# A change to a kernel

A Trainium2 kernel in raw Bass. Each change is traced through the code before it is run; then its result is given, and at the end why.

## The inputs

The reference program's inputs, by name, type and shape:

~~~text
x: float32 [32, 128, 2048]
cond_128: float32 [32, 128]
fside_S_0: float32 [128]
L0_cond_weight: float32 [128, 32, 9]
L0_cond_c_weight: float32 [128, 128]
L1_cond_W0: float32 [128, 128]
L1_cond_b0: float32 [128]
L1_cond_W1: float32 [128, 128]
L1_cond_b1: float32 [128]
L1_cond_W2: float32 [128, 8]
L1_cond_b2: float32 [8]
L1_cond_weight: float32 [8, 128, 128, 1]
L1_cond_bias_k: float32 [8, 128]
L2_cond_W0: float32 [128, 128]
L2_cond_b0: float32 [128]
L2_cond_W1: float32 [128, 128]
L2_cond_b1: float32 [128]
L2_cond_W2: float32 [128, 8]
L2_cond_b2: float32 [8]
L2_cond_weight: float32 [8, 128, 128, 1]
L2_cond_bias_k: float32 [8, 128]
L3_cond_weight: float32 [128, 32, 9]
L3_cond_c_weight: float32 [128, 128]
~~~

## The kernel

This version passes the check below. Parts that the changes do not touch are left out, as marked.

~~~python
from contextlib import ExitStack
import concourse.bass as bass
from concourse import mybir
F32 = mybir.dt.float32
F32R = mybir.dt.float32r
ALU = mybir.AluOpType
ACT = mybir.ActivationFunctionType
AX = mybir.AxisListType
N, C, L = 32, 128, 2048
G = 4
GC = C // G
TAPS, PAD = 9, 4
PH = C // GC
S = L // PH
BLK = 64
ROWS = S // BLK
ROW = (ROWS + 2) * BLK
PLAIN = 1
SHIFTS = TAPS + PH - 1
TURNS = 3 * SHIFTS
ORDER = [*range(PH, 2 * PH), *range(PH), *range(2 * PH, SHIFTS)]
# ... lines 22 to 27 stand in the diff
RELAY = G * DMA
SQ = 32
RUNS = 4
FINE = 5
ATT = 2 * K
BIAS = 2 * G + 1
MIXED = K + 1
SAMPLES = N // G
PLANED = 2
def conditioned_residual_kernel(nc, x, cond, side, conv0_w, ctx0_w, mix1, mix2, conv3_w, ctx3_w, out):
    ctx = ExitStack()
    with ctx:
        def sb(name, shape, dt=F32):
            return ctx.enter_context(nc.sbuf_tensor(name, shape, dt))
        def sem(name):
            return ctx.enter_context(nc.semaphore(name))
        x_in = [sb(f"x_in{i}", [C, L]) for i in range(2)]
        x_full = [sb(f"x_full{i}", [C, PH, ROW]) for i in range(2)]
        x_hi = [sb(f"x_hi{i}", [C, PH, ROW], F32R) for i in range(2)]
        x_lo = [sb(f"x_lo{i}", [C, PH, ROW], F32R) for i in range(2)]
        y_hi = sb("y_hi", [C, G, S], F32R)
# ... lines 49 to 54 stand in the diff
        taps_hi = [sb(f"taps_hi{l}", [C, SHIFTS, C], F32R) for l in range(2)]
        taps_lo = [sb(f"taps_lo{l}", [C, SHIFTS, C], F32R) for l in range(2)]
        mix1_w = sb("mix1_w", [C, K, C])
        mix2_wT = sb("mix2_wT", [C, K, C])
        mat1 = sb("mat1", [C, C])
        mat2T = sb("mat2T", [C, C])
        acc1 = sb("acc1", [C, C])
        acc2 = sb("acc2", [C, C])
        mat1_hi = sb("mat1_hi", [C, C], F32R)
        mat1_lo = sb("mat1_lo", [C, C], F32R)
        mat2T_parts = sb("mat2T_parts", [C, 2, C], F32R)
        prod_sum = sb("prod_sum", [C, C])
        prod = sb("prod", [C, 2, C], F32R)
        mix_w = [sb(f"mix_w{i}", [C, G, 2, C], F32R) for i in range(2)]
# ... lines 69 to 74 stand in the diff
        own_samples = sb("own_samples", [C, SAMPLES])
        o0, o1 = out_sb[0], out_sb[1]
        mlp_col = sb("mlp_col", [C, N + 5])
        side_col = mlp_col[:, N + 4:N + 5]
        condT = mlp_col[:, 0:N]
        taps_raw = [sb(f"taps_raw{l}", [C, TAPS, GC]) for l in range(2)]
        conv_in = [o0[:, 288 * l:288 * l + GC * TAPS].rearrange("o (c k) -> o c k", k=TAPS) for l in range(2)]
        columns = [o0[:, 576 + C * l:704 + C * l] for l in range(2)]
        of_group = sb("of_group", [C, G])
# ... lines 84 to 87 left out
        mlp_rows = out_planes[0:5, 0, 160:288]
# ... lines 89 to 107 left out
        ps = ctx.enter_context(nc.psum_tensor("ps", [C, 8, 512], F32))
# ... lines 109 to 124 left out
        taps_raw_step = [sem(f"taps_raw_step{l}") for l in range(2)]
# ... lines 126 to 139 left out
        bias_tab_done = sem("bias_tab_done")
# ... lines 141 to 169 left out
        conv0_done = sem("conv0_done")
# ... lines 171 to 176 left out
        prod_summed = sem("prod_summed")
# ... lines 178 to 181 left out
        first_lo = sem("first_lo")
        first_lo_pool = sem("first_lo_pool")
        mix_w_spread = [sem(f"mix_w_spread{i}") for i in range(2)]
        mix_done = sem("mix_done")
# ... lines 186 to 191 stand in the diff
        out_act = sem("out_act")
        out_dve = sem("out_dve")
        out_relaid = sem("out_relaid")
# ... lines 195 to 197 left out
        last_evac = [sem(f"last_evac{h}") for h in range(2)]
# ... lines 199 to 204 left out
        def wait(eng, s, value):
            if not isinstance(value, int) or value > 0:
                eng.wait_ge(s, value)
        class Step:
            def __init__(self, half, parity):
                self.half, self.parity, self.i = half, parity, 2 * half + parity
            def has(self, d):
                return not isinstance(self.half, int) or 0 <= self.i + d < N
            def at(self, i):
                return isinstance(self.half, int) and self.i == i
# ... lines 215 to 220 left out
        def bank(t, d):
            return G * t.par(d)
# ... lines 223 to 232 left out
        def half(h):
            return slice(h * S // 2, (h + 1) * S // 2)
        def rows_half(buf, h):
            return buf.rearrange("c p (a b) -> c p a b", a=ROWS)[:, :, :, h * BLK // 2:(h + 1) * BLK // 2]
        def x_half(buf, h):
            return buf[:, h * L // 2:(h + 1) * L // 2].rearrange("c (b a p) -> c p a b", p=PH, a=ROWS)
        def plain(t, d):
            return isinstance(t.half, int) and (t.i + d < PLAIN or t.i + d == N - 1)
        def home(t, d):
            return slice(1, S + 1) if plain(t, d) else slice(BLK, BLK + S)
        def edges(buf, above=slice(0, PH), below=slice(0, PH)):
            v = buf[:, :, :].rearrange("c p (a b) -> c p a b", b=BLK)
            return ((v[:, above, 0, 1:BLK], v[:, above, ROWS, 0:BLK - 1]),
                    (v[:, below, ROWS + 1, 0:BLK - 1], v[:, below, 1, 1:BLK]))
        def mixed(t, d):
# ... lines 248 to 253 stand in the diff
            return buf.rearrange("c (s p) -> c p s", p=PH) if plain(t, d) else \
                buf.rearrange("c (b a p) -> c p a b", p=PH, a=ROWS)
        def row_order(t, d, buf):
            return buf if plain(t, d) else buf.rearrange("c p (a b) -> c p a b", a=ROWS)
        z_last = (x_hi[0], x_lo[0])
        def z_home(t, d):
            return z_last if t.at(N - 1 - d) else (z_hi, z_lo)
        HALF = S // 2
        last_taps = x_in[0][:, 0:4 * HALF].rearrange("c (h g s) -> c h g s", h=2, g=2)
        last_mid = x_in[1][:, :].rearrange("c (h g s) -> c h g s", h=2, g=G)
        last_out = x_full[0][:, :, :].rearrange("c p s -> c (p s)")[:, 0:L].rearrange("c (h g s) -> c h g s", h=2, g=G)
        def blocks(mid):
            return mid.rearrange("c (p o b) -> c b o p", p=PH, o=SQ // PH)
        def columns_of(mid):
            return mid.rearrange("c (p r j) -> c j p r", p=PH, r=SQ)
        def positions(run):
            return run.rearrange("c (j s p) -> c j p s", s=SQ, p=PH)
# ... lines 271 to 278 stand in the diff
            return mix_w[0][rows(p), :, h, :].bitcast(F32), prod[:, h, :].bitcast(F32)
        def spreads(t, d):
            return RELAY * (t.pair(d) + t.par(d))
        @block.sync
        def _(sp):
            def load_x(t, d):
                b = t.i + d
                if isinstance(b, int) and b - 2 < PLANED:
                    wait(sp, x_lo_done, b - 1)
                else:
                    sp.wait_ge(x_planed, b - 1 - PLANED)
                sp.dma_start(x_in[t.par(d)][:, :], x[b]).then_inc(x_loaded[t.par(d)], DMA)
            def relay_out(t, d, phases=range(PH)):
                b = t.i + d
                sp.wait_ge(out_act, 2 * (b + 1))
# ... lines 294 to 300 stand in the diff
                sp.dma_start(out[b].rearrange("(g o) x -> o g x", g=G), out_sb[t.par(d)][:, :]).then_inc(out_stored[t.par(d)], DMA)
            def spread_first():
                sp.wait_ge(prod_hi_done, 1)
                for p in range(2):
                    sp.dma_start(*first_part(p, 0)).then_inc(first_hi, DMA)
                sp.wait_ge(prod_lo_done, 1)
                for p in range(2):
                    sp.dma_start(*first_part(p, 1)).then_inc(first_lo, DMA)
            def spread_mix_w(t, d):
                b = t.i + d
                sp.wait_ge(prod_hi_done, b + 1)
                sp.wait_ge(prod_lo_done, b + 1)
                wait(sp, mix_done, PH * (b - 1))
                for p in range(PH):
                    sp.dma_start(mix_w[t.par(d)][rows(p), :, :, :].rearrange("o g h z -> o g (h z)").bitcast(F32),
# ... lines 316 to 331 left out
            for l, m in enumerate((mix1, mix2)):
                sp.dma_start(mlp_w[l][0], m[0]).then_inc(hidden_w_in[0], DMA)
            sp.dma_start(mlp_rows[4:5, :], side.rearrange("(a c) -> a c", a=1)).then_inc(mlp_rows_in, DMA)
            for l, m in enumerate((mix1, mix2)):
                sp.dma_start(mlp_w[l][1], m[2]).then_inc(hidden_w_in[1], DMA)
            for l, w in enumerate((ctx0_w, ctx3_w)):
                sp.dma_start(ctx_in[l], w).then_inc(ctx_w_in[l], DMA)
            sp.dma_start(conv_in[1], conv3_w).then_inc(conv_w_in[1], DMA)
            sp.dma_start(mix2_in, mix2[6].rearrange("k o i -> o k i")).then_inc(mix2_arrived, DMA)
            sp.dma_start(mix1_w[:, :, :], mix1[6].rearrange("k o i -> o k i")).then_inc(mix1_arrived, DMA)
            sp.dma_start(x_in[1][:, :], x[1]).then_inc(x_loaded[1], DMA)
# ... lines 343 to 350 left out
            def store_group(h, g):
                if g >= 2:
                    sp.wait_ge(last_runs[h], g + 1)
                else:
                    sp.wait_ge(last_biased[h], g + 1)
# ... lines 356 to 363 left out
            sp.wait_ge(out_stored[0], DMA * (N // 2 - 1))
            sp.wait_ge(woven_stored, 2 * DMA)
            sp.wait_ge(out_stored[1], DMA * (N // 2 - 1 + 2 * G))
        @block.gpsimd
        def _(pool):
            def plane_x(t, d):
# ... lines 370 to 373 left out
                pool.wait_ge(conv0_done, G * (b - 1))
                x = x_full[t.par(d)]
                pool.tensor_copy(row_order(t, d, x[:, :, home(t, d)]), x_order(t, d, x_in[t.par(d)][:, :])).then_inc(x_planed, 1)
                if not plain(t, d):
                    pool.wait_ge(x_planed, b + 1 - PLANED)
                    for o, i in full_edges(x):
                        last = pool.tensor_copy(o, i)
                    last.then_inc(x_full_edged, 1)
            def weave_out(t, d):
                b = t.i + d
                pool.wait_ge(out_relaid, RELAY * (b + 1))
# ... lines 385 to 392 left out
            def first_planes(t, d):
# ... lines 394 to 396 left out
                for h in range(2):
# ... lines 398 to 402 left out
                    last = pool.tensor_copy(rows_half(x_full[t.par(d)][:, :, home(t, d)], h), x_half(x_in[t.par(d)], h))
                last.then_inc(x_planed, 1)
                pool.wait_ge(x_planed, 1)
                for o, i in full_edges(x_full[t.par(d)]):
                    last = pool.tensor_copy(o, i)
                last.then_inc(x_full_edged, 1)
# ... lines 409 to 419 left out
            for w in (taps_hi[0], taps_lo[0]):
                pool.memset(w[:, 0:PH - 1, :].bitcast(F32), 0.0).then_inc(taps_zeroed[0], 1)
                pool.memset(w[:, TAPS:SHIFTS, :].bitcast(F32), 0.0).then_inc(taps_zeroed[0], 1)
            for buf in x_hi + x_lo + [z_hi, z_lo]:
                pool.memset(buf[:, :, 0:S + 2:S + 1].bitcast(F32), 0.0).then_inc(halo_done, 1)
# ... lines 425 to 437 left out
            def end_rows(i):
                pool.wait_ge(conv0_done, G * (i + 1))
                for buf in (x_hi[i % 2], x_lo[i % 2]):
                    pool.memset(buf[:, :, S + 1:S + 2].bitcast(F32), 0.0).then_inc(plain_ends, 1)
                if i == N - 3:
                    pool.memset(x_full[i % 2][:, :, S + 1:S + 2], 0.0).then_inc(plain_ends, 1)
            def store_woven(h):
                pool.wait_ge(halves_woven, h + 1)
                pool.dma_start(out[N - 2, :, h * L // 2:(h + 1) * L // 2].rearrange("(g o) x -> o g x", g=G),
# ... lines 447 to 464 stand in the diff
                b, p = t.i + d, t.par(d)
                act.wait_ge(x_planed, b + 1 - PLANED)
                act.wait_ge(conv0_done, G * (b - 1))
                act.activation(x_hi[p][:, :, home(t, d)], x_full[p][:, :, home(t, d)], ACT.Copy).then_inc(x_hi_done, 1)
                if not plain(t, d):
                    act.wait_ge(x_hi_done, b + 1)
                    for o, i in split_edges(t, d, x_hi[p]):
                        last = act.activation(o, i.bitcast(F32), ACT.Copy)
                    last.then_inc(x_hi_edged, 1)
            def edges_low_x(t, d):
                b, p = t.i + d, t.par(d)
                act.wait_ge(x_lo_done, b + 1)
                for o, i in split_edges(t, d, x_lo[p]):
                    last = act.activation(o, i.bitcast(F32), ACT.Copy)
# ... lines 479 to 488 stand in the diff
            def high_x1():
                act.wait_ge(x1_planed, 2)
                act.activation(x_hi[1][:, :, BLK:BLK + S], x_full[1][:, :, BLK:BLK + S], ACT.Copy).then_inc(x_hi_done, 1)
                act.wait_ge(x_hi_done, 2)
                for o, i in edges(x_hi[1]):
                    last = act.activation(o, i.bitcast(F32), ACT.Copy)
                last.then_inc(x_hi_edged, 1)
            def high_y(t):
                b = t.i
                for g in range(G):
                    act.wait_ge(conv0_done, G * b + g + 1)
                    act.activation(y_hi[:, g, :], ps[:, bank(t, 0) + g, :], ACT.Identity,
                                   bias=bias_tab[:, b, g:g + 1]).then_inc(y_hi_done, 1)
            def high_z(t):
                b = t.i
                if t.at(0):
                    act.wait_ge(bias_tab_done, 3)
                for h in range(2):
                    act.wait_ge(mix_done, PH * b + 2 * h + 2)
                    k = bank(t, 0) + 2 * h
                    act.activation(z_home(t, 0)[0][:, 2 * h:2 * h + 2, home(t, 0)], ps[:, k:k + 2, :], ACT.Identity,
                                   bias=bias_tab[:, b, 2 * G:BIAS]).then_inc(z_hi_done, 1)
            def evac_out(t, d):
                b = t.i + d
                wait(act, out_relaid, RELAY * b)
                for g in range(2):
                    act.wait_ge(conv3_done, G * b + g + 1)
                    act.activation(out_taps[:, g, :], ps[:, bank(t, d) + g, :], ACT.Identity,
                                   bias=bias_tab[:, b, G + g:G + g + 1]).then_inc(out_act, 1)
            def taps_high(l, p):
                act.wait_ge(taps_zeroed[l], 4)
# ... lines 520 to 525 stand in the diff
            def gelus(m):
                act.wait_ge(hidden_psum, m + 1)
                act.wait_ge(mlp_cols_done, 1)
                for l in range(2):
                    o, h = hid[l][m], ps[:, 6, 64 + 32 * (2 * m + l):96 + 32 * (2 * m + l)]
                    if m == 1:
                        o = o.rearrange("c (a n) -> c a n", a=G)
                        h = h.rearrange("c (a n) -> c a n", a=1).to_broadcast([C, G, N])
                    act.activation(o, h, ACT.Gelu, bias=mlp_b[l][m]).then_inc(hidden_done, 1)
            def mix2_transposed(h):
                act.wait_ge(mix2T_psum, h + 1)
                act.activation(mix2_wT[:, 4 * h:4 * h + 4, :].rearrange("i k o -> i (k o)"), ps[:, 4 + h, :],
                               ACT.Copy).then_inc(mix2T_done, 1)
            def high_mats(t, d):
                b = t.i + d
                act.wait_ge(prod_done, G * b)
                for n, (hi, mat) in enumerate(((mat1_hi[:, :], mat1), (mat2T_parts[:, 0, :], mat2T))):
                    act.wait_ge(mats_step, 2 * K * b + 2 * (K - 1) + n + 1)
                    act.activation(hi, mat[:, :], ACT.Copy).then_inc(mats_hi_done, 1)
            def one(t):
                if fine(t, 1):
                    high_mats(t, 1)
                if t.has(0):
                    high_y(t)
# ... lines 550 to 555 stand in the diff
                    evac_out(t, -1)
                    if t.at(1):
                        high_z(t)
                    if not plain(t, 1):
# ... lines 560 to 562 left out
                    if not plain(t, 0):
                        edges_z(t)
            def relay_last():
                act.wait_ge(out_act, 2 * (N - 1))
# ... lines 567 to 583 stand in the diff
                    act.wait_ge(out_relaid, RELAY * (N - 1))
                    act.wait_ge(out_stored[0], DMA * (N // 2 - 1))
                act.activation(x_half(out_sb[0], h), rows_half(out_planes[:, :, :], h), ACT.Copy).then_inc(halves_woven, 1)
            def product_out(t, d):
                act.wait_ge(prod_lo_done, t.i + d)
                act.wait_ge(prod_done, G * (t.i + d + 1))
                act.activation(prod_sum[:, :], prod_at(t, d)[:, 0, :], ACT.Copy).then_inc(prod_summed, 1)
# ... lines 591 to 595 left out
                       .then_inc(mlp_rows_in, DMA)
            act.wait_ge(ident_step, 3)
            act.activation(soft[0:1, 56:57], ones[0:1, 0:1], ACT.Gelu).then_inc(gelu_tables, 1)
            act.wait_ge(fold_done, 1)
# ... lines 600 to 607 stand in the diff
                act.activation(own_samples[rows(r), :], ident[rows(r), at:at + SAMPLES], ACT.Copy).then_inc(own_done, 1)
            act.wait_ge(condT_psum, 1)
            act.activation(condT, ps[:, 6, 0:N], ACT.Copy).then_inc(condT_done, 1)
            for p in range(PH):
                taps_high(0, p)
            act.wait_ge(mlp_cols_psum, 1)
            act.activation(mlp_col[:, N:N + 5], ps[:, 6, N:N + 5], ACT.Copy).then_inc(mlp_cols_done, 1)
# ... lines 615 to 618 left out
            for l in range(2):
                act.activation(att_exp[:, l, :], ps[:, 6, 192 + K * l:192 + K * l + K], ACT.Exp,
                               bias=att_max[l], accum_out=att_sum[:, l:l + 1]).then_inc(exp_done, 1)
            act.wait_ge(ctxT_psum, 2)
            for l in range(2):
                act.activation(ctxT[l], ps[:, 7, 128 * l:128 * l + 128], ACT.Copy).then_inc(ctxT_done, 1)
# ... lines 625 to 627 left out
            act.activation(agg[:, :], ps[:, 6, 320:320 + N], ACT.Copy).then_inc(agg_done, 1)
# ... lines 629 to 631 left out
            for l in range(2):
                act.activation(bias_tab[:, :, G * l:G * l + G],
                               ps[:, 7, 128 * l:128 * l + 128].rearrange("c (g n) -> c n g", g=G), ACT.Copy)\
                   .then_inc(bias_tab_done, 1)
# ... lines 636 to 638 left out
            act.activation(bias_tab[:, 0:N, 2 * G], ps[:, 5, 0:N], ACT.Copy).then_inc(bias_tab_done, 1)
            act.wait_ge(bias_tab_done, 3)
# ... lines 641 to 647 left out
            for t in ALL[1:N]:
                one(t)
            relay_last()
            evac_last(0)
# ... lines 652 to 658 stand in the diff
        @block.vector
        def _(dve):
            def low_x(t, d):
                b, p = t.i + d, t.par(d)
                dve.wait_ge(x_hi_done, b + 1)
                dve.tensor_tensor(out=x_lo[p][:, :, home(t, d)], in0=x_full[p][:, :, home(t, d)],
                                  in1=x_hi[p][:, :, home(t, d)].bitcast(F32), op=ALU.subtract).then_inc(x_lo_done, 1)
            def low_direct(b, s, p, done=False):
                last = dve.tensor_tensor(out=x_lo[b][:, p, 1 + s.start:1 + s.stop], in0=planes(x_in[b], s)[:, p, :],
                                         in1=x_hi[b][:, p, 1 + s.start:1 + s.stop].bitcast(F32), op=ALU.subtract)
                if done:
                    last.then_inc(x_lo_done, 1)
# ... lines 671 to 678 left out
            def low_z(t):
                b = t.i
                for h in range(2):
                    dve.wait_ge(z_hi_done, 2 * b + h + 1)
                    k = bank(t, 0) + 2 * h
                    dve.scalar_tensor_tensor(out=z_home(t, 0)[1][:, 2 * h:2 * h + 2, home(t, 0)], in0=ps[:, k:k + 2, :],
                                             scalar=bias_tab[:, b, 2 * G:BIAS],
                                             in1=z_home(t, 0)[0][:, 2 * h:2 * h + 2, home(t, 0)].bitcast(F32),
                                             op0=ALU.add, op1=ALU.subtract).then_inc(z_lo_done, 1)
            def evac_out(t, d):
                b = t.i + d
                wait(dve, out_relaid, RELAY * b)
                for g in range(2, G):
                    dve.wait_ge(conv3_done, G * b + g + 1)
                    dve.tensor_scalar(out_taps[:, g, :], ps[:, bank(t, d) + g, :],
                                      bias_tab[:, b, G + g:G + g + 1], None, ALU.add).then_inc(out_dve, 1)
            def mix_matrices(t, d, steps=range(K)):
                b = t.i + d
                wait(dve, prod_done, G * b)
                for k in steps:
                    if t.at(-d):
                        dve.wait_ge(mix2T_done, 1 + k // 4)
                    for l, (w, mat, acc) in enumerate(((mix1_w, mat1, acc1), (mix2_wT, mat2T, acc2))):
# ... lines 702 to 709 left out
                        dve.scalar_tensor_tensor(out=o, in0=inputs[0], scalar=att_tab[:, b, K * l + k:K * l + k + 1],
                                                 in1=inputs[1], op0=ALU.mult, op1=ALU.add).then_inc(mats_step, 1)
# ... lines 712 to 719 left out
            def split_product(t, d):
# ... lines 721 to 729 left out
                if not t.at(1 - d):
                    dve.tensor_reduce(out=prod_sum[:, :], in_=prod_at(t, d).rearrange("m r (h z) -> m z h r", z=C), axis=AX.XY,
                                      op=ALU.add).then_inc(prod_summed, 1)
                dve.wait_ge(prod_summed, b + 1)
# ... lines 734 to 738 left out
            def turn_taps(l):
                dve.wait_ge(conv_w_in[l], DMA)
                dve.transpose(taps_raw[l][:, :, :], conv_in[l].rearrange("o c t -> o t c")).then_inc(taps_raw_step[l], 1)
                dve.wait_ge(fold_done, 1)
                dve.wait_ge(taps_raw_step[l], 1)
                dve.tensor_tensor(out=taps_raw[l][:, PAD, :], in0=taps_raw[l][:, PAD, :], in1=fold[:, :], op=ALU.add)\
                   .then_inc(taps_raw_step[l], 1)
            def taps_low(l, p):
                dve.wait_ge(taps_hi_done[l], p + 1)
                dve.tensor_tensor(out=phase_columns(taps_lo, l, p), in0=taps_raw[l][:, :, :],
                                  in1=phase_columns(taps_hi, l, p).bitcast(F32), op=ALU.subtract)\
                   .then_inc(taps_lo_done[l], 1)
            def one(t):
                if t.has(1):
# ... lines 753 to 755 left out
                if t.has(0):
                    low_y(t)
                if t.has(1):
                    split_product(t, 1)
# ... lines 760 to 765 stand in the diff
                    evac_out(t, -1)
# ... lines 767 to 772 stand in the diff
                        if g >= 2:
                            dve.wait_ge(last_evac[h], g - 1)
                        else:
                            dve.wait_ge(last_conv_done[h], g + 1)
                        taps = last_taps[:, h, g - 2, :] if g >= 2 else ps[:, last_bank(h) + g, 0:HALF]
                        dve.transpose(blocks(last_mid[:, h, g, :]), taps).then_inc(last_turned[h], 1)
                    for g in pair:
                        dve.wait_ge(last_turned[h], g + 1)
# ... lines 781 to 790 stand in the diff
                mix_matrices(t, 1)
                evac_out(t, -1)
                low_x(t, 1)
                low_z(t)
                split_product(t, 1)
            def ctx_columns(l):
                dve.scalar_tensor_tensor(
                    out=ctx_cols[l],
                    in0=ps[:, 7, 256 + N * l:256 + N * l + N].rearrange("c (a n) -> c a n", a=1).to_broadcast([C, G, N]),
                    scalar=side_col,
                    in1=of_group[:, :].rearrange("c (g a) -> c g a", a=1).to_broadcast([C, G, N]),
                    op0=ALU.add, op1=ALU.mult).then_inc(ctx_cols_done, 1)
# ... lines 803 to 806 left out
            dve.tensor_reduce(out=of_group[:, :], in_=ident[:, :].rearrange("c (g o) -> c g o", g=G), axis=AX.X,
                              op=ALU.add).then_inc(of_group_done, 1)
            for w in (taps_hi[1], taps_lo[1]):
                dve.memset(w[:, 0:PH - 1, :].bitcast(F32), 0.0).then_inc(taps_zeroed[1], 1)
                dve.memset(w[:, TAPS:SHIFTS, :].bitcast(F32), 0.0).then_inc(taps_zeroed[1], 1)
            turn_taps(0)
            dve.wait_ge(halo_done, HALOS)
            for h in range(2):
                dve.wait_ge(x0_halves[h], DMA)
                last = dve.tensor_copy(x_hi[0][:, :, 1 + half(h).start:1 + half(h).stop], planes(x_in[0], half(h)))
            last.then_inc(x_hi_done, 1)
# ... lines 818 to 864 left out
            dve.wait_ge(bias_tab_done, 3)
# ... lines 866 to 880 left out
        def _(pe):
            def conv_turns(first_bank, l, hi, lo, done, turns, step):
                for n in turns:
                    k, d = n // SHIFTS, ORDER[n % SHIFTS]
                    w, a = ((taps_hi[l], hi), (taps_lo[l], hi), (taps_hi[l], lo))[k]
                    c = step * (d // PH)
                    for g in range(G):
                        tile = pe.matmul(ps[:, first_bank + g, :], w[rows(g), d, :],
# ... lines 889 to 910 stand in the diff
                hi, lo, full = x_hi[t.par(0)], x_lo[t.par(0)], x_full[t.par(0)]
                step = 1 if plain(t, 0) else BLK
                near, far = WHOLE[:PH], WHOLE[PH:]
                pe.wait_ge(x_hi_done, b + 1)
                if t.at(N - 1):
# ... lines 916 to 935 stand in the diff
                    pe.wait_ge(x_hi_done, b + 1)
                    wait(pe, out_act, 2 * (b - 1))
                    wait(pe, out_dve, 2 * (b - 1))
                for low in (False, True):
                    part = [n for n in turns if (n >= 2 * SHIFTS) == low]
# ... lines 941 to 945 left out
                    conv_turns(bank(t, 0), 0, *x, conv0_done, inside, 1 if plain(t, 0) else BLK)
                    if across:
                        if t.at(PLAIN):
                            pe.wait_ge(far_zeroed, FAR)
                        pe.wait_ge(x_lo_edged if low else x_hi_edged, b + 1 - PLAIN)
                        conv_turns(bank(t, 0), 0, *x, conv0_done, across, BLK)
            def conv3(t, d, turns=range(TURNS)):
                b = t.i + d
                if turns[0] == 0:
                    pe.wait_ge(z_lo_done, 2 * (b + 1))
                    if not plain(t, d):
                        if t.at(PLAIN - d):
                            pe.wait_ge(far_zeroed, FAR)
                        pe.wait_ge(z_edged, b + 1 - PLAIN)
                    if t.at(1):
                        pe.wait_ge(taps_hi_done[1], PH)
                    if t.at(1) or t.at(2):
                        pe.wait_ge(prod_summed, b + 2)
                conv_turns(bank(t, d), 1, z_hi, z_lo, conv3_done, turns, 1 if plain(t, d) else BLK)
            def last_conv(h):
# ... lines 966 to 977 stand in the diff
                                         a[rows(g), d % PH, s:s + HALF], start=(n == 0), stop=(n == TURNS - 1))
                        if n == TURNS - 1:
                            tile.then_inc(last_conv_done[h], 1)
            def product(t, d):
                b = t.i + d
                pe.wait_ge(mats_step, 2 * K * (b + 1))
                at = prod_at(t, d)
                if t.at(-d) or t.at(1 - d):
                    if t.at(1 - d):
                        pe.wait_ge(z_lo_done, 1)
                    pe.matmul(at[:, 0, :], mat1[:, :], mat2T[:, :], start=True, stop=True).then_inc(prod_done, G)
                elif not fine(t, d):
                    if t.at(2 - d):
                        pe.wait_ge(z_lo_done, 2 * b)
                    else:
                        pe.wait_ge(y_lo_done, G * b)
                    for r in range(G):
                        pe.matmul(at[:, r, :], mat1[rows(r), :], mat2T[rows(r), :], start=True, stop=True)\
                          .then_inc(prod_done, 1)
                else:
                    pe.wait_ge(mats_lo_done, 2 * (b - FINE + 1))
                    pe.wait_ge(y_lo_done, G * b)
                    for n, w in enumerate((mat1_hi, mat1_lo)):
                        for r in range(G):
                            part = pe.matmul(at[:, r, :], w[rows(r), :], mat2T_parts[rows(r), :, :].rearrange("m h z -> m (h z)"),
                                             start=(n == 0), stop=(n == 1))
                            if n == 1:
                                part.then_inc(prod_done, 1)
            def mix(t):
                b, w = t.i, mix_w[t.par(0)]
                pe.wait_ge(y_lo_done, G * (b + 1))
                terms = [(g, h, a) for g in range(G) for h, a in ((0, y_hi), (0, y_lo), (1, y_hi))]
                if t.at(0):
                    terms.sort(key=lambda term: term[1])
                    pe.wait_ge(first_hi, 3 * DMA)
                    pe.wait_ge(first_hi_pool, DMA)
                else:
                    pe.wait_ge(mix_w_spread[t.par(0)], spreads(t, 0))
                if t.has(1) and not (t.at(0) or t.at(1)):
                    pe.wait_ge(prod_summed, b + 2)
                for n, (g, h, a) in enumerate(terms):
                    if t.at(0) and n == 2 * G:
                        pe.wait_ge(first_lo, 2 * DMA)
                        pe.wait_ge(first_lo_pool, 2 * DMA)
                    for p in range(PH):
                        tile = pe.matmul(ps[:, bank(t, 0) + p, :], w[rows(p), g, h, :], a[rows(p), g, :],
# ... lines 1024 to 1031 stand in the diff
                elif t.has(0) and not t.at(1):
                    conv0_mixed(t)
                if t.at(1):
                    conv3(t, -1, range(SHIFTS))
# ... lines 1036 to 1052 stand in the diff
                pe.wait_ge(att_tab_done, 1)
                for k in range(4):
                    last = pe.transpose(ps[:, 4 + h, 128 * k:128 * k + 128], mix2_in[:, 4 * h + k, :], ident[:, :])
                last.then_inc(mix2T_psum, 1)
            def mixed_bias(k):
# ... lines 1058 to 1063 left out
                last = pe.matmul(ps[:, 5, 0:N], w, a, start=(k == 0), stop=(k == MIXED - 1))
                if k == MIXED - 1:
                    last.then_inc(mixed_psum, 1)
            def contexts():
                pe.wait_ge(ctxT_done, 2)
                pe.wait_ge(att_tab_done, 1)
                for l in range(2):
                    last = pe.matmul(ps[:, 7, 256 + N * l:256 + N * l + N], ctxT[l], condT, start=True, stop=True)
                last.then_inc(ctx_psum, 1)
            def conv_biases():
                pe.wait_ge(ctx_cols_done, 2)
                pe.wait_ge(columns_done, 2)
                for l in range(2):
                    last = pe.matmul(ps[:, 7, 128 * l:128 * l + 128], columns[l],
                                     ctx_cols[l].rearrange("c g n -> c (g n)"), start=True, stop=True)
                last.then_inc(bias_psum, 1)
            def hidden(m):
# ... lines 1081 to 1085 left out
                for l in range(2):
                    at = 64 + 32 * (2 * m + l)
                    last = pe.matmul(ps[:, 6, at:at + 32], mlp_w[l][m], condT if m == 0 else hid[l][0],
                                     start=True, stop=True)
                last.then_inc(hidden_psum, 1)
            def logits():
# ... lines 1092 to 1097 left out
                for l in range(2):
                    last = pe.matmul(o, hid[l][1], key_pair[:, K * l:K * l + ATT], start=False, stop=(l == 1))
                last.then_inc(logits_psum, 1)
# ... lines 1101 to 1109 left out
            zero, first = Step(0, 0), Step(0, 1)
# ... lines 1111 to 1125 left out
            for l in range(2):
                pe.wait_ge(ctx_w_in[l], DMA)
                last = pe.transpose(ps[:, 7, 128 * l:128 * l + 128], ctx_in[l], ident[:, :])
            last.then_inc(ctxT_psum, 2)
# ... lines 1130 to 1148 left out
            pe.wait_ge(bias_tab_done, 3)
            pe.wait_ge(prod_summed, 1)
# ... lines 1151 to 1187 left out
~~~

## The check

Each version is built for the chip and then run in the instruction-level simulator with its race detector on. The run must end, and the outputs must be finite and agree with the reference within bounds. A version can fail by a data race, a semaphore race, a deadlock, NaN or inf, wrong values, a read of memory that it has not written, or a refusal by the build. The simulator fills memory that was never written with NaN and refuses most reads of bytes that still belong to an earlier tile.

## Change 1, to the kernel above

~~~diff
--- before.py
+++ after.py
@@ -22,6 +22,7 @@
 WHOLE = [*range(PH, 2 * PH), PH - 1, 2 * PH]
 PARTIAL = PH - 1
 FIRST_MIXED = 2
+FIRST_FULL_Z = 1
 K = 8
 D = 128
 DMA = 16
@@ -49,6 +50,7 @@
         y_lo = sb("y_lo", [C, G, S], F32R)
         z_hi = sb("z_hi", [C, PH, ROW], F32R)
         z_lo = sb("z_lo", [C, PH, ROW], F32R)
+        z_full = sb("z_full", [C, PH, ROW])
         out_taps = sb("out_taps", [C, G, S])
         out_planes = sb("out_planes", [C, PH, S])
         out_sb = [sb(f"out_sb{i}", [C, L]) for i in range(2)]
@@ -69,6 +71,7 @@
         att_tab = sb("att_tab", [C, N, ATT])
         agg = sb("agg", [C, N])
         bias_tab = sb("bias_tab", [C, N, BIAS])
+        bias_last = sb("bias_last", [C, G])
         ident = sb("ident", [C, C])
         fold = sb("fold", [C, GC])
         ones = sb("ones", [C, C])
@@ -186,6 +189,12 @@
         z_hi_done = sem("z_hi_done")
         z_lo_done = sem("z_lo_done")
         z_edged = sem("z_edged")
+        z_full_done = sem("z_full_done")
+        z_full_edged = sem("z_full_edged")
+        bias_last_in = sem("bias_last_in")
+        last_taps_zeroed = sem("last_taps_zeroed")
+        last_taps_hi_done = sem("last_taps_hi_done")
+        last_taps_lo_done = sem("last_taps_lo_done")
         plain_ends = sem("plain_ends")
         far_zeroed = sem("far_zeroed")
         conv3_done = sem("conv3_done")
@@ -248,6 +257,8 @@
             return not isinstance(t.half, int) or t.i + d >= FIRST_MIXED
         def split_edges(t, d, buf):
             return edges(buf, slice(PH - 1, PH), slice(0, 1)) if mixed(t, d) else edges(buf)
+        def full_z(t, d):
+            return not isinstance(t.half, int) or FIRST_FULL_Z <= t.i + d < N - 1
         def full_edges(buf):
             return edges(buf, slice(0, PARTIAL), slice(1, PH))
         def x_order(t, d, buf):
@@ -271,8 +282,9 @@
         def last_bank(h):
             return G * (1 - h)
         def phase_columns(w, l, p):
-            view = w[l][:, p:p + TAPS, :]
-            return view[:, :, GC * p:GC * p + GC] if l == 0 else view[:, :, p:C:PH]
+            return w[l][:, p:p + TAPS, GC * p:GC * p + GC]
+        def last_columns(w, p):
+            return w[0][:, p:p + TAPS, p:C:PH]
         def rows(r):
             return slice(GC * r, GC * r + GC)
         def first_part(p, h):
@@ -294,7 +306,7 @@
                 sp.wait_ge(out_dve, 2 * (b + 1))
                 wait(sp, out_woven, b)
                 for p in phases:
-                    sp.dma_start(out_planes[:, p, :], out_taps[p:C:PH, :, :]).then_inc(out_relaid, DMA)
+                    sp.dma_start(out_planes[:, p, :], out_taps[rows(p), :, :]).then_inc(out_relaid, DMA)
             def store(t, d):
                 b = t.i + d
                 sp.wait_ge(out_woven, b + 1)
@@ -447,18 +459,29 @@
                                out_sb[0][:, h * L // 2:(h + 1) * L // 2]).then_inc(woven_stored, DMA)
             for buf in x_hi + x_lo + [z_hi, z_lo]:
                 pool.memset(buf[:, :, ROW - 1:ROW].bitcast(F32), 0.0).then_inc(far_zeroed, 1)
-            for buf in x_full:
+            for buf in x_full + [z_full]:
                 pool.memset(buf[:, :, 0:ROW:ROW - 1], 0.0).then_inc(far_zeroed, 1)
             spread_first()
             first_planes(ALL[1], 1)
+            def bias_for_last():
+                pool.wait_ge(bias_tab_done, 3)
+                for p in range(PH):
+                    pool.dma_start(bias_last[p:C:PH, :], bias_tab[rows(p), N - 1, G:2 * G]).then_inc(bias_last_in, DMA)
+            def zero_last_taps():
+                pool.wait_ge(conv0_done, G * N)
+                for w in (taps_hi[0], taps_lo[0]):
+                    pool.memset(w[:, :, :].bitcast(F32), 0.0).then_inc(last_taps_zeroed, 1)
             for t in ALL[2:N]:
                 if t.i >= N - 2:
                     end_rows(t.i - 1)
+                if t.i == N // 2:
+                    bias_for_last()
                 one(t)
+            zero_last_taps()
             store_woven(0)
             store_woven(1)
         HALOS = 6
-        FAR = 8
+        FAR = 9
         @block.scalar
         def _(act):
             def high_x(t, d):
@@ -479,10 +502,23 @@
                 last.then_inc(x_lo_edged, 1)
             def edges_z(t):
                 for z, done in ((z_hi, z_hi_done), (z_lo, z_lo_done)):
+                    if z is z_lo and full_z(t, 0):
+                        whole_z(t)
                     act.wait_ge(done, 2 * (t.i + 1))
-                    for o, i in edges(z):
+                    for o, i in (edges(z, slice(PH - 1, PH), slice(0, 1)) if full_z(t, 0) else edges(z)):
                         last = act.activation(o, i.bitcast(F32), ACT.Copy)
                 last.then_inc(z_edged, 1)
+            def whole_z(t):
+                b = t.i
+                for h in range(2):
+                    act.wait_ge(z_lo_done, 2 * b + h + 1)
+                    k = bank(t, 0) + 2 * h
+                    act.activation(z_full[:, 2 * h:2 * h + 2, home(t, 0)], ps[:, k:k + 2, :], ACT.Identity,
+                                   bias=bias_tab[:, b, 2 * G:BIAS]).then_inc(z_full_done, 1)
+                act.wait_ge(z_full_done, 2 * (b + 1 - FIRST_FULL_Z))
+                for o, i in full_edges(z_full):
+                    last = act.activation(o, i, ACT.Copy)
+                last.then_inc(z_full_edged, 1)
             def plane_x1(h):
                 act.wait_ge(x_loaded[1], DMA)
                 act.activation(rows_half(x_full[1][:, :, BLK:BLK + S], h), x_half(x_in[1], h), ACT.Copy).then_inc(x1_planed, 1)
@@ -520,6 +556,10 @@
                 act.wait_ge(taps_raw_step[l], 2)
                 act.activation(phase_columns(taps_hi, l, p), taps_raw[l][:, :, :], ACT.Copy)\
                    .then_inc(taps_hi_done[l], 1)
+            def last_taps_high():
+                act.wait_ge(last_taps_zeroed, 2)
+                for p in range(PH):
+                    act.activation(last_columns(taps_hi, p), taps_raw[1][:, :, :], ACT.Copy).then_inc(last_taps_hi_done, 1)
             def spread_first():
                 act.wait_ge(prod_hi_done, 1)
                 act.dma_start(*first_part(2, 0)).then_inc(first_hi, DMA)
@@ -550,6 +590,7 @@
                 if t.has(1):
                     high_x(t, 1)
                 if t.at(N - 1):
+                    last_taps_high()
                     high_z(t)
                     evac_out(t, -1)
                 else:
@@ -567,17 +608,18 @@
                 act.wait_ge(out_dve, 2 * (N - 1))
                 act.wait_ge(out_woven, N - 2)
                 for p in range(2, PH):
-                    act.dma_start(out_planes[:, p, :], out_taps[p:C:PH, :, :]).then_inc(out_relaid, DMA)
+                    act.dma_start(out_planes[:, p, :], out_taps[rows(p), :, :]).then_inc(out_relaid, DMA)
             def evac_last(h):
+                act.wait_ge(bias_last_in, PH * DMA)
                 for g in range(2, G):
                     act.wait_ge(last_conv_done[h], g + 1)
                     act.activation(last_taps[:, h, g - 2, :], ps[:, last_bank(h) + g, 0:HALF], ACT.Identity,
-                                   bias=bias_tab[:, N - 1, G + g:G + g + 1]).then_inc(last_evac[h], 1)
-            def bias_last():
+                                   bias=bias_last[:, g:g + 1]).then_inc(last_evac[h], 1)
+            def bias_second_half():
                 for g in range(2):
                     act.wait_ge(last_runs[1], g + 1)
                     o = last_out[:, 1, g, :]
-                    act.activation(o, o, ACT.Identity, bias=bias_tab[:, N - 1, G + g:G + g + 1])\
+                    act.activation(o, o, ACT.Identity, bias=bias_last[:, g:g + 1])\
                        .then_inc(last_biased[1], 1)
             def weave_half(h):
                 if h == 0:
@@ -600,8 +642,8 @@
             act.activation(columns[0].rearrange("c (p o) -> c p o", p=PH),
                            fold[:, :].rearrange("c (a o) -> c a o", a=1).to_broadcast([C, PH, GC]), ACT.Copy)\
                 .then_inc(columns_done, 1)
-            act.activation(columns[1].rearrange("c (o p) -> c o p", p=PH),
-                           fold[:, :].rearrange("c (o a) -> c o a", a=1).to_broadcast([C, GC, PH]), ACT.Copy)\
+            act.activation(columns[1].rearrange("c (p o) -> c p o", p=PH),
+                           fold[:, :].rearrange("c (a o) -> c a o", a=1).to_broadcast([C, PH, GC]), ACT.Copy)\
                 .then_inc(columns_done, 1)
             for r in range(G):
                 at = (GC + SAMPLES) * r
@@ -652,7 +694,7 @@
             weave_half(0)
             weave_half(1)
             evac_last(1)
-            bias_last()
+            bias_second_half()
             act.wait_ge(last_runs[1], G)
             act.dma_start(out[N - 1, rows(G - 1), L // 2:L].rearrange("o (i x) -> o i x", i=RUNS), last_out[:, 1, G - 1, :])\
                .then_inc(out_stored[1], DMA)
@@ -760,6 +802,7 @@
                 if t.has(1) and not t.at(2):
                     low_x(t, 1)
                 if t.at(N - 1):
+                    last_taps_low()
                     low_z(t)
                     evac_out(t, -1)
                 else:
@@ -767,6 +810,13 @@
                     if t.at(2):
                         low_x(t, 1)
                     low_z(t)
+            def last_taps_low():
+                dve.wait_ge(last_taps_zeroed, 2)
+                for p in range(PH):
+                    dve.wait_ge(last_taps_hi_done, p + 1)
+                    dve.tensor_tensor(out=last_columns(taps_lo, p), in0=taps_raw[1][:, :, :],
+                                      in1=last_columns(taps_hi, p).bitcast(F32), op=ALU.subtract)\
+                       .then_inc(last_taps_lo_done, 1)
             def turn_last(h):
                 for pair in (range(2), range(2, G)):
                     for g in pair:
@@ -781,10 +831,11 @@
                         dve.transpose(positions(last_out[:, h, g, :]), columns_of(last_mid[:, h, g, :]))\
                            .then_inc(last_runs[h], 1)
             def bias_first_half():
+                dve.wait_ge(bias_last_in, PH * DMA)
                 for g in range(2):
                     dve.wait_ge(last_runs[0], g + 1)
                     o = last_out[:, 0, g, :]
-                    dve.tensor_scalar(o, o, bias_tab[:, N - 1, G + g:G + g + 1], None, ALU.add)\
+                    dve.tensor_scalar(o, o, bias_last[:, g:g + 1], None, ALU.add)\
                        .then_inc(last_biased[0], 1)
             def second(t):
                 low_y(t)
@@ -889,22 +940,25 @@
                                          a[rows(g), d % PH, c:c + S], start=(n == 0), stop=(n == TURNS - 1))
                         if n == TURNS - 1:
                             tile.then_inc(done, 1)
-            def whole_turns(first_bank, l, hi, lo, turns, step, first):
+            def whole_turns(first_bank, l, hi, lo, turns, step, first=False, done=None):
                 for k, d in turns:
                     w, a = ((taps_hi[l], hi), (taps_lo[l], hi), (taps_hi[l], lo))[k]
                     c = step * (d // PH)
                     for g in range(G):
-                        pe.matmul(ps[:, first_bank + g, :], w[rows(g), d, :], a[rows(g), d % PH, c:c + S],
-                                  start=(first and (k, d) == turns[0]), stop=False)
-            def partial_turns(first_bank, l, full, done, step):
+                        tile = pe.matmul(ps[:, first_bank + g, :], w[rows(g), d, :], a[rows(g), d % PH, c:c + S],
+                                         start=(first and (k, d) == turns[0]), stop=(done is not None and (k, d) == turns[-1]))
+                        if done is not None and (k, d) == turns[-1]:
+                            tile.then_inc(done, 1)
+            def partial_turns(first_bank, l, full, step, first=False, done=None):
                 for n in range(PARTIAL):
                     for g in range(G):
                         for p in range(PH):
                             d = n if p <= n else n + TAPS
                             c = step * (d // PH)
                             tile = pe.matmul(ps[rows(p), first_bank + g, :], taps_raw[l][rows(g), d - p, :],
-                                             full[rows(g), d % PH, c:c + S], start=False, stop=(n == PARTIAL - 1))
-                        if n == PARTIAL - 1:
+                                             full[rows(g), d % PH, c:c + S], start=(first and n == 0),
+                                             stop=(done is not None and n == PARTIAL - 1))
+                        if done is not None and n == PARTIAL - 1:
                             tile.then_inc(done, 1)
             def conv0_mixed(t, middle=None):
                 b = t.i
@@ -916,20 +970,34 @@
                     pe.wait_ge(plain_ends, 3)
                 wait(pe, out_act, 2 * (b - 1))
                 wait(pe, out_dve, 2 * (b - 1))
-                whole_turns(bank(t, 0), 0, hi, lo, [(k, d) for k in range(2) for d in near], step, True)
+                whole_turns(bank(t, 0), 0, hi, lo, [(k, d) for k in range(2) for d in near], step, first=True)
                 if not plain(t, 0):
                     pe.wait_ge(x_hi_edged, b + 1 - PLAIN)
-                whole_turns(bank(t, 0), 0, hi, lo, [(k, d) for k in range(2) for d in far], step, False)
+                whole_turns(bank(t, 0), 0, hi, lo, [(k, d) for k in range(2) for d in far], step)
                 if not plain(t, 0):
                     pe.wait_ge(x_full_edged, b + 1 - PLANED)
                 pe.wait_ge(x_lo_done, b + 1)
-                whole_turns(bank(t, 0), 0, hi, lo, [(2, d) for d in near], step, False)
+                whole_turns(bank(t, 0), 0, hi, lo, [(2, d) for d in near], step)
                 if not plain(t, 0):
                     pe.wait_ge(x_lo_edged, b + 1 - PLAIN)
-                whole_turns(bank(t, 0), 0, hi, lo, [(2, d) for d in far], step, False)
+                pe.wait_ge(z_lo_done, 2 * b)
+                pe.wait_ge(z_full_edged, b - FIRST_FULL_Z)
+                if t.at(2):
+                    pe.wait_ge(taps_raw_step[1], 2)
+                whole_turns(bank(t, 0), 0, hi, lo, [(2, d) for d in far], step)
                 if middle:
                     middle()
-                partial_turns(bank(t, 0), 0, full, conv0_done, step)
+                partial_turns(bank(t, 0), 0, full, step, done=conv0_done)
+            def conv3_mixed(t, turns, middle):
+                b = t.i - 1
+                order = [(k, d) for k in range(2) for d in WHOLE] + [(2, d) for d in WHOLE]
+                if t.at(2):
+                    pe.wait_ge(prod_summed, b + 2)
+                partial_turns(bank(t, -1), 1, z_full, BLK, first=True)
+                pe.wait_ge(z_edged, b + 1 - PLAIN)
+                whole_turns(bank(t, -1), 1, z_hi, z_lo, order[:turns], BLK)
+                middle()
+                whole_turns(bank(t, -1), 1, z_hi, z_lo, order[turns:], BLK, done=conv3_done)
             def conv0(t, turns=range(TURNS)):
                 b = t.i
                 if turns[0] == 0:
@@ -966,12 +1034,14 @@
                 if h == 0:
                     pe.wait_ge(z_lo_done, 2 * N)
                     pe.wait_ge(plain_ends, 5)
+                    pe.wait_ge(last_taps_hi_done, PH)
+                    pe.wait_ge(last_taps_lo_done, PH)
                 else:
                     pe.wait_ge(out_act, 2 * (N - 1))
                     pe.wait_ge(out_dve, 2 * (N - 1))
                 for n in range(TURNS):
                     k, d = n // SHIFTS, n % SHIFTS
-                    w, a = ((taps_hi[1], z_last[0]), (taps_lo[1], z_last[0]), (taps_hi[1], z_last[1]))[k]
+                    w, a = ((taps_hi[0], z_last[0]), (taps_lo[0], z_last[0]), (taps_hi[0], z_last[1]))[k]
                     s = d // PH + HALF * h
                     for g in range(G):
                         tile = pe.matmul(ps[:, last_bank(h) + g, 0:HALF], w[rows(g), d, :],
@@ -1024,8 +1094,7 @@
                                          start=(n == 0), stop=(n == 3 * G - 1))
                         if n == 3 * G - 1:
                             tile.then_inc(mix_done, 1)
-            MID = TURNS // 2
-            LATER = 20
+            LATER = 4
             def one(t):
                 if t.at(2):
                     conv0_mixed(t, lambda: product(t, 0))
@@ -1036,17 +1105,10 @@
                     pe.wait_ge(taps_lo_done[1], PH)
                     conv3(t, -1, range(SHIFTS, TURNS))
                     mix(t)
-                    return
-                mid = MID + 4 if t.at(2) else MID if t.at(N - 1) else LATER
-                if t.has(-1):
-                    conv3(t, -1, range(mid))
-                if t.has(1):
-                    product(t, 1)
-                if t.at(N - 1):
-                    mix(t)
-                if t.has(-1):
-                    conv3(t, -1, range(mid, TURNS))
-                if t.has(0) and not t.at(N - 1):
+                elif t.at(N - 1):
+                    conv3_mixed(t, LATER, lambda: mix(t))
+                else:
+                    conv3_mixed(t, LATER, lambda: product(t, 1))
                     mix(t)
             def mix2_transposes(h):
                 pe.wait_ge(mix2_arrived, DMA)
~~~

### Trace

1. The diff, hunk by hunk.
 - `FIRST_FULL_Z = 1`.
 - New SBUF: `z_full` [C,4,640] fp32 and `bias_last` [C,4]. Six new semaphores.
 - `full_z` predicate.
 - `phase_columns` becomes phase-major for both layers; `last_columns` keeps the strided form on `w[0]`.
 - The relays read `out_taps[rows(p)]`, on sync and scalar.
 - Pool: memset of the `z_full` ends, `bias_for_last`, `zero_last_taps`; FAR goes from 8 to 9.
 - Scalar: `edges_z`, `whole_z`, `last_taps_high`, bias reads from `bias_last`, `columns[1]` reordered.
 - Vector: `last_taps_low` and the bias source.
 - Tensor: `whole_turns`/`partial_turns` signatures, new waits in `conv0_mixed`, new `conv3_mixed`, `last_conv` on `taps_hi[0]`, `one` rewritten.

2. Space. PH=4, S=512, ROWS=8, ROW=640. Bytes per partition: x_in 16384; x_full, x_hi, x_lo 61440; y 16384; z_hi/z_lo 20480; z_full 10240; out_taps, out_planes, out_sb 32768; taps 24576; mix1_w/mix2_wT 8192; mats and accs 2048; split mats 2048; prod_sum and prod 1536; mix_w 8192; att_tab 2048; agg 128; bias_tab 1152; bias_last 16; ident, fold, ones 1152; own_samples 32; mlp_col 148; taps_raw 2304; of_group 16. The sum is 211284. The Trainium skill's SBUF page gives about 208 KiB usable, about 212,800 bytes, so about 1,500 remain. Lines 84-87 and 89-107 are left out; `mlp_rows` and `conv_in` are views into existing buffers, but whether everything there is a view is not printed. The printed sum fits narrowly.

3. Layout of conv3. Does every reader follow the new phase-major order? Output partition is now 32p+o. The relay copies `out_taps[rows(p), :, :]`, 32x4x512, into `out_planes[:, p, :]`, c=4o+g, the same element order as before. `columns[1]` becomes "c (p o)", so `bias_tab[:, b, G+g]` is also phase-major. The last sample stays o-major: `last_columns` writes `p:C:PH`, and `bias_last[p:C:PH]` takes `bias_tab[rows(p)]`, so partition 4o+p gets row 32p+o. All agree.

4. Arithmetic of `conv3_mixed`. WHOLE is shifts 3..8. Partial n=0 gives d=0 for p=0 and d=9 for p=1..3; tap d-p is 0, 8, 7, 6. n=1 gives d=1 for p=0,1 and d=10 for p=2,3; n=2 gives d=2 for p=0..2 and d=11 for p=3. Phase p needs d=p..p+8, and the two sets cover it once. Reads of `z_full` are phases 0..2 at column 0 and phases 1..3 at column 128; `full_edges` fills exactly those sides. Columns 0 and 639 come from the pool memset. `z_hi`/`z_lo` need phase 3 above (d=3) and phase 0 below (d=8), which are the slices passed to `edges`.

5. Accumulation bits. Does `start=True` on four partial matmuls in one bank clear one another? Each writes `ps[rows(p), ...]`, one quadrant, and for n=0 exactly one matmul goes to each bank x quadrant. The skill's PSUM page bounds `first_mm` clearing to the quadrants written. The 18 whole turns then add with start False; `done` fires on turn (2,8), once per g. Different row groups g use different banks.

6. Readiness of `z_full`. Scalar increments `z_full_done` twice per sample and waits 2b (2 for b=1, 60 for b=30), then `z_full_edged` once. `conv0_mixed` waits `b - FIRST_FULL_Z`: 1 at t=2, 15 at t=16, 30 at t=31; samples 1..30 give 30, since `full_z` stops before N-1. The end memset is ordered by `far_zeroed` 9 (2+2+2+2+1), waited in conv0 at t=1 on the tensor queue.

7. May `whole_z(t)` overwrite `z_full` while conv3 of t-1 reads it? Scalar's `evac_out(t, -1)` stands earlier in `one` and waits conv3_done for g=0 and 1, which come on the last whole turn, after all partial turns; the skill says matmuls complete in program order. Closed.

8. PSUM sharing. `whole_z` half h waits `z_lo_done` 2b+h+1, so vector has left those two banks, and vector's other half is in other banks. At t=2, `product(t, 0)` itself waits, for these banks, only z_lo_done 4; could its matmul hit sample 1's banks while scalar still reads them? The new wait on `z_full_edged` 1 precedes `middle()` in `conv0_mixed`. It also precedes `conv3_mixed`'s first write. The wait `prod_summed` 3 at t=2 is kept, so that product is consumed before conv3 starts. `prod_at` is left out, but this order holds for either parity.

9. Cycle on the new wait? Scalar's `whole_z(t)` needs mix(t) and low_z(t), both issued in step t; conv0 of t+1 comes after mix(t) on the tensor queue. Nothing that `whole_z(t)` waits for in step t needs conv0 of t+1. Removed waits of `conv3`: z_lo_done 2(b+1) returns as 2*b with b=t; z_edged is repeated; far_zeroed was met at t=1; taps_hi_done[1] and taps_lo_done[1] were met at t=1. `taps_raw_step[1]` 2 is waited at t=2.

10. End phase. Pool waits conv0_done 128, so no conv0 matmul still reads `taps_hi[0]`/`taps_lo[0]`, then clears both (count 2). Scalar waits 2, writes four phases; vector waits 2 and p+1; `last_conv` waits 4 and 4. Could pool be stuck ahead of this on output 30, evacuated only after `last_taps_high`? `weave_half` on scalar weaves output N-2, and `relay_last` expects out_woven N-2, so pool's weaves end at output 29, whose evacuation belongs to step 30. Pool's `one` is left out, but these counts exclude a cycle. `z_last` is x_hi[0]/x_lo[0], while conv0 of 31 reads index 1.

11. `bias_for_last`: four DMAs of 16, issued at t=16 after bias_tab_done 3; both readers wait 64. The function once called `bias_last` is renamed, so the buffer name is not shadowed. Every printed call of the changed helpers uses the new parameters. Memset and Copy write F32/F32R SBUF, and pool touches no PSUM.

12. Weighing. No fault follows from the printed lines. The riskiest new access is scalar's late read of z in PSUM followed by conv3's first partial write to the same bank; `pe.wait_ge(z_full_edged, b - FIRST_FULL_Z)` closes it. The remaining doubt is the margin of about 1,500 bytes beside unprinted allocations. The forecast is a pass.

Verdict before the run: it passes the check (chance of passing: 77 in 100).

### Result

The version passed the check. It also gave the right result on a Trainium2 chip.

## Why change 1 passed

A near version failed with a data race:

~~~text
PsumBankConflict: PSUM bank conflict (core 0): Activation READ(ps) and the earlier DVE READ(ps) both use PSUM bank 4, partitions 0-31, and nothing orders them: the earlier instruction is DVE instruction #106 and engine Activation is only synchronized with DVE instructions through #105.
[cut]
~~~

From that version to this one:

~~~diff
--- before.py
+++ after.py
@@ -512,5 +512,5 @@
                 b = t.i
                 for h in range(2):
-                    act.wait_ge(mix_done, PH * b + 2 * h + 2)
+                    act.wait_ge(z_lo_done, 2 * b + h + 1)
                     k = bank(t, 0) + 2 * h
                     act.activation(z_full[:, 2 * h:2 * h + 2, home(t, 0)], ps[:, k:k + 2, :], ACT.Identity,
~~~

The easiest place to break was the second scalar read of mixed PSUM in `whole_z`. Scalar reads `ps[:, k:k + 2, :]` in `high_z`; vector then reads the same banks in `low_z`, which waits `z_hi_done`; scalar returns to them in `whole_z`. In `edges_z`, `whole_z(t)` stands before `act.wait_ge(done, 2 * (t.i + 1))` for `z_lo`, so that wait comes too late to order the two reads.

The line that keeps it right is `act.wait_ge(z_lo_done, 2 * b + h + 1)`. `low_z` increments `z_lo_done` once per half. At b=1 the half in banks 4 and 5 waits for 3, and the half in banks 6 and 7 waits for 4.

The near version waited `mix_done` at `PH * b + 2 * h + 2`, which scalar had already met in `high_z`; it orders matmuls before scalar and says nothing of vector's read in `low_z`. The message fits: Activation READ against an earlier DVE READ, bank 4, with scalar synchronized only through #105. It names `ps` and not the functions; `low_z` and `whole_z` of b=1, the first sample with `full_z`, are the likely pair.

The message supplies the rule, and the Trainium skill's PSUM page agrees: ScalarE and VectorE reads of one bank x quadrant collide too, and colliding reads mostly return wrong data. The near version on a chip: not run.

The trace in hindsight. The forecast was right. Step 8 decided it: "`whole_z` half h waits `z_lo_done` 2b+h+1, so vector has left those two banks" is the ordering the near version lacked. Step 12 ranked a different guard of the same scalar read first, the one against conv3's later write; that guard exists too.

The byte sum recounts to 211284, leaving about 1,500 of about 212,800; the waits recount to 2 and 60, and to 1, 15 and 30; FAR recounts to 9.

Step 2 rested on left-out allocations, and the passing build settles that the space suffices. Step 10 rested partly on pool's left-out `one`; the simulator and chip runs show no hang there. Step 6 took the `far_zeroed` wait at t=1 through the left-out definition of `across`; the pass raised no fault there.

To carry over. When a change makes one engine read a PSUM bank again after another engine's read, check that its wait covers that other engine's read of that half, since two reads collide as well and a producer's semaphore raised before that read does not order them.
